# A change to a kernel

A Trainium2 kernel in Tile. Each change is traced through the code before it is run; then its result is given, and at the end why.

## The inputs

The reference program's inputs, by name, type and shape:

~~~text
x: float32 [2, 2048, 512]
ctx_1024: float32 [2, 77, 512]
mask_BxS2_ff1: float32 [2, 77]
g_xattn: float32 [2]
g_ffn: float32 [2]
L0_xattn_Wq: float32 [512, 512]
L0_xattn_bq: float32 [512]
L0_xattn_Wk: float32 [512, 512]
L0_xattn_bk: float32 [512]
L0_xattn_Wv: float32 [512, 512]
L0_xattn_bv: float32 [512]
L0_xattn_Wo: float32 [512, 512]
L0_xattn_bo: float32 [512]
L0_ffn_rhs: float32 [512, 512]
L1_xattn_Wq: float32 [1024, 512]
L1_xattn_Wk: float32 [1024, 512]
L1_xattn_Wv: float32 [1024, 512]
L1_xattn_Wo: float32 [512, 1024]
L1_xattn_bo: float32 [512]
L1_ffn_prototypes: float32 [32, 512]
L1_ffn_B: float32 [32, 16, 512]
L1_ffn_A: float32 [32, 512, 16]
L1_ffn_bias: float32 [32, 512]
L1_ffn_temp: float32 []
~~~

## The kernel

This version passes the check below. Parts that the changes do not touch are left out, as marked.

~~~python
import math
from contextlib import ExitStack
import numpy as np
import concourse.bacc as bacc
import concourse.bass as bass
import concourse.tile as tile
from concourse import bass_isa, bass_utils, mybir
from concourse._compat import with_exitstack
F16 = mybir.dt.float16
F32 = mybir.dt.float32
I32 = mybir.dt.int32
AF = mybir.ActivationFunctionType
ALU = mybir.AluOpType
AX = mybir.AxisListType
PSUM = bass.MemoryType.PSUM
DRAM = bass.MemoryType.DRAM
P = 128
D = 512
NB = 2
T = 2048
S = 77
H = 16
FL = H * S
NBLK = 10
FLP = NBLK * P
LO = FLP - P
MID = LO + FLP - FL
NT = NB * T // P
TPB = T // P
NE = 32
EPS = 1e-5
MAGIC = 12582912.0
LN15 = 15.0 * math.log(2.0)
BIG = 32768.0
G1 = [(0, 6), (6, 12), (12, 16)]
def blk_heads(b):
    lo = b * P
    hi = min(lo + P, FL) - 1
    return lo // S, hi // S + 1
def blk_rows(b):
    return min(P, FL - b * P)
class Clock:
    HOP = 0.0
    slack, infl = 0.0, 1.0
    SAME = {"PE": 0.0, "DVE": 0.127, "ACT": 0.143, "POOL": 0.096, "DMA": 0.0}
    OTHER = {"PE": 0.2, "DVE": 0.15, "ACT": 0.15, "POOL": 0.09, "DMA": 0.0}
    def __init__(self):
        self.free = {e: [[0.0, 1e9]] for e in ("PE", "DVE", "ACT", "POOL", "PORT")}
        self.acc, self.end, self.prog, self.warm, self.floor, self.dmas = {}, 0.0, [], 3.4, 0.0, []
        self.ops, self.last, self.log = [], [], []
    @staticmethod
    def span(ap):
        d = list(ap.ap)
        size = 2 if ap.dtype == F16 else 4
        off, p0, p1 = ap.offset, 0, 1
        if ap.space != DRAM:
            row, n = d.pop(0)
            p0, off = divmod(off, row)
            p1 = p0 + n
        return ap.tensor.name, off * size, (off + sum((n - 1) * s for s, n in d) + 1) * size, p0, p1
    def busy(self, t):
        return max([a[4] for q in self.acc.get(t.tensor.name, ()) for a in q], default=0.0)
    def when(self, ap):
        n, lo, hi, p0, p1 = self.span(ap)
        return max([a[4] for q in self.acc.get(n, ()) for a in q if lo < a[1] and hi > a[0]], default=0.0)
# ... lines 66 to 79 left out
    def spans(self, me, reads, writes):
        rd, wr = [self.span(v) for v in reads], [self.span(v) for v in writes]
        return rd, [(wr[0][0], 0, 2048, 0, P)] if me == "PE" else wr
    def probe(self, stages, reads, writes):
        eng, cost, port = stages[0]
        t = self.ready(eng, *self.spans(eng, reads, writes))
        return self.fit(self.free, eng, t, cost, port)[1] + cost
# ... lines 87 to 100 left out
    def seek(gaps, t, cost):
        i = len(gaps) - 1
        while i and gaps[i - 1][1] >= t + cost:
            i -= 1
        while max(gaps[i][0], t) + cost > gaps[i][1]:
            i += 1
        return i, max(gaps[i][0], t)
    def fit(self, free, me, t, cost, port):
        while True:
            i, f = self.seek(free[me], t, cost)
            if not port:
                return [(me, i)], f
            j, g = self.seek(free["PORT"], f, cost)
            if g <= f:
                return [(me, i), ("PORT", j)], f
            t = g
    @staticmethod
    def take(gaps, i, first, cost):
        s, e = gaps[i]
        gaps[i : i + 1] = [g for g in ([s, first], [first + cost, e]) if g[1] - g[0] > 0.03]
# ... lines 121 to 167 left out
    def refine(self, rounds):
# ... lines 169 to 171 left out
        for i, (_, deps) in enumerate(self.ops):
# ... lines 173 to 177 left out
        for _ in range(rounds):
# ... lines 179 to 184 left out
        return best
    def add(self, fn, stages, reads, writes, order, alts=None):
        alts = [([(e, c * (1.0 if e == "PE" else self.infl), g) for e, c, g in s], late, f)
                for s, late, f in alts or [(stages, 0.0, fn)]]
# ... lines 189 to 221 left out
def _cols(ap):
    n = 1
    for s in ap.shape[1:]:
        n *= s
    return n
class Engine:
    def __init__(self, e, name, clock):
        self.e, self.name, self.clock = e, name, clock
    def __getattr__(self, op):
        f = getattr(self.e, op)
        def call(*a, **k):
            outs, ins = self.parts(a, k)
            self.clock.add(lambda: f(*a, **k), self.stages(op, outs, ins, ALU.pow in a), ins, outs, self.name)
        return call
    @staticmethod
    def parts(a, k):
        aps = [v for v in a if hasattr(v, "tensor")]
        kws = {n: v for n, v in k.items() if hasattr(v, "tensor")}
        outs = [kws.pop(n) for n in ("out", "accum_out") if n in kws]
        if "out" not in k and aps:
            outs.insert(0, aps.pop(0))
        return outs, aps + list(kws.values())
    def stages(self, op, outs, ins, power=False):
        o = outs[0]
        n = _cols(o)
        if "dma" in op:
            tr = "transpose" in op
            b = n * o.shape[0] * (2 if o.dtype == F16 else 4)
            return [("HWDGE", 0.62 if tr else 0.45, 0.65),
                    ("DMA", 0.875e-3 * n if tr else b / 360e3, 0.95 + self.clock.slack)]
        nm = self.name
        if nm == "PE":
            return [(nm, max((4 if ins[0].dtype == F32 else 1) * n * 0.4167e-3 + 0.0037, 0.027), 0.0)]
        ni = max([n] + [_cols(v) for v in ins])
        ptr = sum(1 for v in ins[1:] if _cols(v) == 1)
        ps = any(v.space == PSUM for v in ins)
        if nm == "ACT":
            return [(nm, 0.095 + ni * 0.833e-3 + 0.093 * (ptr + (len(outs) > 1)) - 0.045 * ps, 0.0)]
        inner = [v for v in ins if v.space != PSUM and _cols(v) > 1]
        if nm == "DVE":
            c, two = 1.04e-3, o.space != PSUM and not ps and n > 1
            fast = op in ("tensor_copy", "tensor_scalar")
# ... lines 264 to 277 left out
def first_of(choices, *a):
    alts = []
    for e, op, late in choices:
        outs, ins = e.parts(a, {})
        st = e.stages(op, outs, ins)
        alts.append((st, late, lambda f=getattr(e.e, op): f(*a)))
    c = e.clock
    best = min(range(len(alts)), key=lambda i: c.probe(alts[i][0], ins, outs) + alts[i][1] * alts[i][0][0][1])
    st, late, fn = alts.pop(best)
    alts.insert(0, (st, late, fn))
    c.add(fn, st, ins, outs, choices[best][0].name, alts)
@with_exitstack
def flamingo(ctx: ExitStack, tc: tile.TileContext, I, out):
    nc = tc.nc
    opt = dict(first=(11, 10, 4, 4, 3),carve=('uuuu', 'utt'),bufs=(11, 12, 4, 5, 4, 2),pol=(9, 0, 0.2, 0, -0.5),pr=(10, 0, 5, 5, 0, 0, 0, 0),keep=5,bias=(1,0.6,1),win=-1,bonus=(0, 0, 0, -2),load='wk0 wv0 wk1_0 wq0 wk1_1 wo0 rhs wv1_1 wq1_1 wq1_0 wv1_0 wo1_0 wo1_1 At Bt',l1=1,res=(0, 1),ref=2,lat=(.05,.1,1),whole=(6,1,1,0,0))
    opt.update(I.get("_opt", {}))
    ck = Clock()
    ck.HOP, ck.slack, ck.infl = opt.get("lat", (0.18, 0.0, 1.0))
    V, SC, G, PE, SY = (Engine(e, n, ck) for e, n in (
        (nc.vector, "DVE"), (nc.scalar, "ACT"), (nc.gpsimd, "POOL"), (nc.tensor, "PE"), (nc.sync, "SP")))
    bias_ = opt.get("bias", (0.0, 0.0, 0.0))
    def tt(*a):
        first_of(((V, "tensor_tensor", bias_[0]), (G, "tensor_tensor", 0.0)), *a)
    def cpy(*a):
        first_of(((V, "tensor_copy", bias_[1]), (SC, "copy", 0.0)), *a)
    def zero(t):
        first_of(((V, "memset", bias_[2]), (G, "memset", 0.0)), t, 0.0)
    cp = ctx.enter_context(tc.tile_pool(name="cp", bufs=1))
    pp = ctx.enter_context(tc.tile_pool(name="pp", bufs=1))
    dr = ctx.enter_context(tc.tile_pool(name="dr", bufs=1, space=DRAM))
    psp = ctx.enter_context(tc.tile_pool(name="psp", bufs=1, space=PSUM))
    banks = [psp.tile([P, 512], F32, tag=f"bank{i}", name=f"bank{i}") for i in range(8)]
    dvb = banks.pop()
    def ct(name, shape, dt=F32):
        return cp.tile(shape, dt, tag=name, name=name)
    def mm(but=None):
        t = min((b for b in banks if b is not but), key=ck.busy)
        banks.remove(t)
        banks.append(t)
        return t
    slots = {}
    def slot_pool(tag, shape, dt, n):
        slots[tag] = {"free": [], "shape": shape, "dt": dt, "left": n, "n": 0}
    def acq(tag, keep=0):
        r = slots[tag]
        while r["left"] + len(r["free"]) <= keep:
            yield False
        if r["left"]:
            r["left"] -= 1
            r["n"] += 1
            t = cp.tile(r["shape"], r["dt"], tag=f"{tag}_{r['n']}", name=f"{tag}_{r['n']}")
            if tag == "pp":
                V.memset(t[:, FL:], 0.0)
            return t
        t = min(r["free"], key=ck.when)
        r["free"] = [q for q in r["free"] if q is not t]
        return t
    def rel(tag, t):
        slots[tag]["free"].append(t)
    def carve(t, tags):
        flat = t.rearrange("p a n -> p (a n)")
        o = 0
        for g in tags:
            g = {"u": "u", "E": "E", "p": "pp", "t": "pt"}[g]
            n = {"u": D, "E": FL, "pp": FLP // 2, "pt": FLP // 2}[g]
            v = flat[:, o : o + n]
            o += n
            if g == "pp":
                v = f16v(v)
                V.memset(v[:, FL:], 0.0)
            elif g == "pt":
                v = f16v(v).rearrange("p (a n) -> p a n", n=P)
            rel(g, v)
    def until(*names):
        while not all(sw.get(n) for n in names):
            yield False
    def f16v(t):
        return t.bitcast(F16)
    nx, nu, ne, npp, npt, nw = opt.get("bufs", (10, 17, 4, 4, 6, 4))
    n1 = opt.get("first", (10, 8, 4, 2, 2))
    for tag, shape, dt, n in (("x", [P, D], F32, n1[0]), ("u", [P, D], F32, n1[1]), ("E", [P, FL], F32, n1[2]),
                              ("pp", [P, FLP], F16, n1[3]), ("pt", [P, NBLK, P], F16, n1[4]),
                              ("W", [P, 4, D], F32, nw)):
        slot_pool(tag, shape, dt, n)
    def split(h, l, src, scale):
        SC.activation(h, src, AF.Copy, scale=scale)
        V.scalar_tensor_tensor(l, src, scale, h, ALU.mult, ALU.subtract)
# ... lines 365 to 372 left out
    unmagic = ct("unmagic", [P, 1])
    V.memset(unmagic, -MAGIC)
    mx = ct("mx", [P, 18 + P])
    V.memset(mx, 0.0)
    ipad = pp.tile([P, 320], F16, tag="ipad", name="ipad")
    V.memset(ipad, 0.0)
    G.affine_select(out=ipad[:, 96:224], in_=ipad[:, 96:224], compare_op=ALU.not_equal, fill=1.0,
                    base=0, pattern=[[-1, P]], channel_multiplier=1)
    eye = pp.tile([P, P], F32, tag="eye", name="eye")
    V.tensor_copy(eye, ipad[:, 96:224])
    ctxT = pp.tile([P, 4, NB, S], F32, tag="ctxT", name="ctxT")
    SY.dma_start(out=ctxT, in_=I["ctxT"].rearrange("(k p) b s -> p k b s", p=P))
    cols = ct("cols", [P, 16])
    SY.dma_start(out=cols, in_=I["cols"])
    bq, bk, bv, bo1 = (cols[:, i : i + 4] for i in range(0, 16, 4))
    row = pp.tile([P, D + NB * S + 5], F32, tag="row", name="row")
    mk = row[:, D : D + NB * S].rearrange("p (b s) -> p b s", b=NB)
    gv = row[:, D + NB * S : D + NB * S + 4]
    tmpb = row[:, D + NB * S + 4 :]
    def absmax(c0, src):
        n = len(src.shape) - 1
        V.tensor_reduce(mx[: src.shape[0], c0 : c0 + 1], src, (AX.X, AX.XY, AX.XYZ)[n - 1],
                        ALU.max, apply_absolute_value=True)
    def norm2(c0, src, junk=None):
        n = _cols(src)
        j = None
        if junk is None:
            j = yield from acq("E")
            junk = f16v(j)
        jv = junk[: src.shape[0], :n]
        if len(src.shape) == 3:
            jv = jv.rearrange("p (a b) -> p a b", a=src.shape[1])
        c = mx[: src.shape[0], c0 : c0 + 1]
        SC.activation(jv, src, AF.Square, accum_out=c)
        G.tensor_tensor(c, c, phalf[: src.shape[0], :1], ALU.pow)
        if j is not None:
            rel("E", j)
        yield True
    def gmax(name, c0, c1):
        k = c1 - c0
        am = ct(name, [P, k])
        cb = ct(name + "_r", [8, P])
        ps = mm()
        PE.transpose(ps[:, :P], mx[:, c0 : c0 + P], eye)
        V.tensor_reduce(cb[:k, :1], ps[:k, :P], AX.X, ALU.max)
        V.tensor_copy(cb[:k, 1:], cb[:k, :1].broadcast_to([k, P - 1]))
        ps = mm()
        PE.transpose(ps[:, :k], cb[:k, :], eye[:k, :k])
        V.tensor_scalar(am, ps[:, :k], 1e-15, None, ALU.max)
        return am
    def pow2_of(name, am):
        k = am.shape[-1]
        e = ct(name + "_e", [P, k])
        V.tensor_scalar(e.bitcast(I32), am.bitcast(I32), 0x7F800000, None, ALU.bitwise_and)
        s = ct(name + "_s", [P, k])
        V.reciprocal(s, e)
        V.tensor_scalar(s, s, 8192.0, None, ALU.mult)
        return s
    def bound(name, am, add=None):
        t = ct(name, [P, 1])
        V.tensor_tensor(t, am[:, 1:2], am[:, 2:3], ALU.max)
        V.tensor_scalar(t, t, am[:, 0:1], 64.0, ALU.mult, ALU.mult)
        if add is not None:
            V.tensor_tensor(t, t, add, ALU.add)
        V.tensor_scalar(t, t, 1e-15, None, ALU.max)
        return pow2_of(name + "2", t)
    W = {}
    A = ct("A", [P, 4, 2, FL], F16)
    U = ct("U", [P, NBLK, 2, D], F16)
    BB = ct("BB", [P, 4, 2, D], F16)
    AA = ct("AA", [P, 4, 2, D], F16)
    Bh, Bl, Ah, Al = BB[:, :, 0], BB[:, :, 1], AA[:, :, 0], AA[:, :, 1]
    def w32(t):
        return t.bitcast(F32).rearrange("p (k n) -> p k n", k=4)
# ... lines 447 to 464 left out
            def at(k):
                q = slots[k]
                return 0.0 if q["left"] else min([ck.when(t) for t in q["free"]], default=1e9)
# ... lines 468 to 480 left out
    def early_over():
        while not sw.get("late") or len(slots["Wu"]["free"]) < 2:
            yield False
    def wget(n):
        while n not in W:
            yield False
        return W[n]
    def wrel(n):
        rel(wtag[n], W.pop(n))
    def proj(wt, evac):
        for m2 in range(2):
            ps = mm()
            for m in range(2):
                mo = 2 * m2 + m
                o = ps[:, m * NB * S : (m + 1) * NB * S]
                for k in range(4):
                    PE.matmul(o, wt[:, k, mo * P : (mo + 1) * P], ctxT[:, k].rearrange("p b s -> p (b s)"),
                              start=(k == 0), stop=(k == 3))
            evac(m2, ps)
            yield True
    def evac_bias(dst, bias):
        def f(m2, ps):
            for m in range(2):
                mo = 2 * m2 + m
                SC.activation(dst[:, mo, :], ps[:, m * NB * S : (m + 1) * NB * S], AF.Identity,
                              bias=bias[:, mo : mo + 1])
        return f
    kst = ct("kst", [P, H, S], F16)
    v0 = ct("v0", [P, 2, NBLK, 96], F16)
    v0f = ct("v0f", [P, D], F16)
    wq0h = ct("wq0h", [P, 4, D], F16)
    wq0l = ct("wq0l", [P, 4, D], F16)
    wo0h = ct("wo0h", [P, 4, D], F16)
    wo0l = ct("wo0l", [P, 4, D], F16)
    c0 = ct("c0", [P, 1])
    c1 = ct("c1", [P, 1])
    kf = pp.tile([P, 4, NB * S], F32, tag="kf", name="kf")
    vf = pp.tile([P, 4, NB * S], F32, tag="vf", name="vf")
    kst1_d = dr.tile([P, H, S], F16, tag="kst_d", name="kst_d")
    kb_d = dr.tile([2, H, S], F16, tag="kb_d", name="kb_d")
    v01_d = dr.tile([P, 2 * NBLK * 96], F16, tag="v0_d", name="v0_d")
    v0f1_d = dr.tile([P, D], F16, tag="v0f_d", name="v0f_d")
    A1_d = dr.tile([P, 8, FL], F16, tag="A_d", name="A_d")
    U1_d = dr.tile([4, 2, P, FLP], F16, tag="U_d", name="U_d")
    S_ = {}
    tg = ct("tg", [P, 4])
    cf = ct("cf", [P, 1])
    gb0 = ct("gb0", [P, D])
    anyv = ct("anyv", [P, NB])
    sKb = ct("sKb", [P, NB])
    sBb = ct("sBb", [P, NB])
    def build_k(b, dst):
        t = yield from acq("E")
        hl = f16v(t)[:, : 8 * S].rearrange("p (a g s) -> p a g s", a=2, g=4)
        split(hl[:, 0], hl[:, 1], kf[:, :, b * S : (b + 1) * S], sKb[:, b : b + 1])
        m = kst[96:] if b == 0 else f16v(t)[96:, 8 * S : 8 * S + FL].rearrange("p (h s) -> p h s", s=S)
        cpy(m, mk[96:, b, :].unsqueeze(1).broadcast_to([32, H, S]))
        for i, a in enumerate((0, 1, 0)):
            for j in range(4):
                d = dst[32 * i : 32 * i + 32].rearrange("p (g j) s -> p g j s", j=4)
                SY.dma_start(out=d[:, :, j, :], in_=hl[32 * j : 32 * j + 32, a])
        yield True
        yield from until("bsel", "q")
        ps2 = mm(), mm()
        bl = f16v(t)[:4, 8 * S + FL : 16 * S + FL].rearrange("p (a g s) -> p a g s", a=2, g=4)
        for g2, ps in enumerate(ps2):
            for g in range(2):
                PE.matmul(ps[:4, g * S : (g + 1) * S], bsel[:, 2 * g2 + g, :], kf[:, 2 * g2 + g, b * S : (b + 1) * S],
                          start=True, stop=True)
            gs = slice(2 * g2, 2 * g2 + 2)
            split(bl[:, 0, gs], bl[:, 1, gs], ps[:4, : 2 * S].rearrange("p (g s) -> p g s", g=2), sBb[:4, b : b + 1])
        d = (kb_d if b == 0 else dst[96:98]).rearrange("a (g j) s -> j a g s", j=4)
        for a in range(2):
            SY.dma_start(out=d[:, a], in_=bl[:, a])
        if b == 0:
            SY.dma_start(out=dst[96:98], in_=kb_d)
        else:
            SY.dma_start(out=dst[98:], in_=m[2:])
        rel("E", t)
        yield True
    def prepK():
        w = yield from wget("wk0")
        yield from proj(w, evac_bias(kf, bk))
        wrel("wk0")
        absmax(0, kf)
        yield True
        S_["K"] = pow2_of("sK", gmax("amK", 0, 1))
        yield from until("row")
        V.tensor_scalar(sKb, anyv, S_["K"], None, ALU.mult)
        sw["kf"] = True
        yield from build_k(0, kst)
        sw["k"] = True
# ... lines 573 to 591 left out
    def prepQ():
# ... lines 593 to 603 left out
        V.tensor_scalar(sBb, anyv, c0, 1.0 / (512.0 * BIG), ALU.mult, ALU.mult)
        V.reciprocal(c0, c0)
        V.tensor_scalar(c0, c0, 512.0 * 32.0 ** -0.5, None, ALU.mult)
        sw["c0"] = True
        split(wq0h, wq0l, w, sWq)
        yield True
        wrel("wq0")
        sw["q"] = True
    def build_v(b, v0, v0f):
        for hl in range(2):
            vs = yield from acq("E")
            vbd = f16v(vs)[:, : 4 * 564].rearrange("p (g n) -> p g n", g=4)
            zero(vbd)
            for j in range(4):
                r = slice(32 * j, 32 * j + 32)
                c = slice(128 + j * S, 128 + (j + 1) * S)
                src = vf[r, :, b * S : (b + 1) * S]
                SC.activation(vbd[r, :, c], src, AF.Copy, scale=S_["V"][r, :])
                if hl:
                    V.scalar_tensor_tensor(vbd[r, :, c], src, S_["V"][r, :], vbd[r, :, c],
                                           ALU.mult, ALU.subtract)
            yield True
            for half in range(2):
                ps = mm()
                for q in range(5):
                    k = half * 5 + q
                    h0, h1 = blk_heads(k)
                    o = ps[:, q * 96 : q * 96 + 96]
                    gs = sorted({h // 4 for h in range(h0, h1)})
                    for i, g in enumerate(gs):
                        w0 = 128 + 128 * k - 308 * g
                        st = 96 - 32 * (4 * g - h0)
                        PE.matmul(o, vbd[:, g, w0 : w0 + 128], ipad[:, st : st + 96],
                                  start=(i == 0), stop=(i == len(gs) - 1))
                cpy(v0[:, hl, half * 5 : half * 5 + 5, :],
                        ps[:, :480].rearrange("p (q n) -> p q n", n=96))
                yield True
            rel("E", vs)
        V.memset(v0f, 0.0)
        h0, h1 = blk_heads(0)
        SC.copy(v0f[:, : (h1 - h0) * 32], v0[:, 0, 0, : (h1 - h0) * 32])
    def prepV():
        w = yield from wget("wv0")
        yield from proj(w, evac_bias(vf, bv))
        wrel("wv0")
        absmax(2, vf)
        yield True
        w = yield from wget("wo0")
        yield from norm2(3, w, wo0h.rearrange("p k n -> p (k n)"))
        yield True
        s1 = pow2_of("s1", gmax("am1", 2, 4))
        S_["V"], sWo = s1[:, 0:1], s1[:, 1:2]
        yield from until("row")
        V.tensor_tensor(c1, s1[:, 0:1], sWo, ALU.mult)
        V.reciprocal(c1, c1)
        V.tensor_tensor(c1, c1, tg[:, 0:1], ALU.mult)
        yield from build_v(0, v0, v0f)
        sw["v"] = True
        split(wo0h, wo0l, w, sWo)
        wrel("wo0")
        sw["o"] = True
        yield True
    def prep0b():
        yield from build_k(1, kst1_d)
        vs = yield from acq("E")
        v01 = f16v(vs)[:, : 2 * NBLK * 96].rearrange("p (a k n) -> p a k n", a=2, k=NBLK)
        fs = yield from acq("u")
        v0f1 = f16v(fs)[:, :D]
        yield from build_v(1, v01, v0f1)
        SY.dma_start(out=v01_d, in_=f16v(vs)[:, : 2 * NBLK * 96])
        SY.dma_start(out=v0f1_d, in_=v0f1)
        rel("E", vs)
        rel("u", fs)
        sw["0b"] = True
        yield True
    rsb = ct("rsb", [P, D])
# ... lines 680 to 685 left out
        ps = mm()
        for k in range(4):
            PE.transpose(ps[:, k * P : (k + 1) * P], rmx[:, k * P : (k + 1) * P], eye)
        sc = ct("rsc", [P, 2, 4])
# ... lines 690 to 710 left out
        sw["R"] = True
    c3 = ct("c3", [P, 1])
    c4 = ct("c4", [P, 1])
    def heads_of(kt):
        return kt.rearrange("p (m r s) -> p m r s", m=8, r=2)
    def compact(name):
        return pp.tile([P, 8, S], F32, tag=name, name=name)
    def pairs():
        kt = yield from acq("E")
        zero(kt)
        return kt
    def evac_heads(kt, kc, i):
        def f(m2, ps):
            p4 = ps[:, : 4 * S].rearrange("p (m b s) -> p m b s", m=2, b=2)
            mo = 4 * i + 2 * m2
            for r in range(2):
                rs = slice(64 * r, 64 * r + 64)
                cpy(heads_of(kt)[rs, mo : mo + 2, r, :], p4[rs, :, 0, :])
            cpy(kc[:, mo : mo + 2, :], p4[:, :, 1, :])
        return f
    def norm_heads(c0, c1, kt, kc, junk=None):
        yield from norm2(c0, kt, junk)
        yield from norm2(c1, kc, junk)
        V.tensor_tensor(mx[:, c0 : c0 + 1], mx[:, c0 : c0 + 1], mx[:, c1 : c1 + 1], ALU.max)
    def fold(ps, wof, m, kt, h0, h1):
        for pr in range(h0 // 2, h1 // 2):
            PE.matmul(ps[:, (2 * pr - h0) * S : (2 * pr - h0 + 2) * S], wof(pr)[:, m * P : (m + 1) * P],
                      kt[:, 2 * pr * S : 2 * (pr + 1) * S], start=True, stop=True)
    def prepA():
        yield from wget("wk1_0")
        kt = yield from pairs()
        kc = compact("k1")
        for i in range(2):
            w = yield from wget(f"wk1_{i}")
            yield from proj(w, evac_heads(kt, kc, i))
            wrel(f"wk1_{i}")
        yield from norm_heads(4, 7, kt, kc, A[:, 0].rearrange("p a n -> p (a n)"))
        yield True
        wq1 = []
        for i in range(2):
            w = yield from wget(f"wq1_{i}")
            yield from norm2(5 + i, w, A[:, 1 + i].rearrange("p a n -> p (a n)"))
            wq1.append(w)
            yield True
        sA = bound("sA", gmax("am2", 4, 7))
        S_["A"], S_["k1"] = sA, kc
        V.reciprocal(c3, sA)
        V.tensor_scalar(c3, c3, 2.0 ** -14, None, ALU.mult)
        yield True
        for h0, h1 in G1:
            for ki in range(4):
                ps = mm()
                fold(ps, lambda pr: wq1[pr // 4][:, pr % 4, :], ki, kt, h0, h1)
                split(A[:, ki, 0, h0 * S : h1 * S], A[:, ki, 1, h0 * S : h1 * S], ps[:, : (h1 - h0) * S], sA)
                yield True
        rel("E", kt)
        wrel("wq1_0")
        wrel("wq1_1")
        sw["A"] = True
    def prepU():
        yield from wget("wv1_0")
        kt = yield from pairs()
        kc = compact("v1")
        for i in range(2):
            w = yield from wget(f"wv1_{i}")
            yield from proj(w, evac_heads(kt, kc, i))
            wrel(f"wv1_{i}")
        yield from norm_heads(8, 16, kt, kc)
        absmax(11, bo1)
        yield True
        wo1 = []
        for i in range(2):
            w = yield from wget(f"wo1_{i}")
            yield from norm2(9 + i, w)
            wo1.append(w)
            yield True
        am3 = gmax("am3", 8, 12)
        sU = bound("sU", am3, am3[:, 3:4])
        S_["U"], S_["v1"] = sU, kc
        V.reciprocal(c4, sU)
        V.tensor_scalar(c4, c4, tg[:, 1:2], 2.0 ** -15, ALU.mult, ALU.mult)
        yield True
        yield from early_over()
        for m in range(4):
            hl = []
            for a in range(2):
                t = yield from acq("pp", 1 - a)
                hl.append(t)
            for h0, h1 in G1:
                ps = mm()
                fold(ps, lambda pr: wo1[pr // 4][:, pr % 4, :], m, kt, h0, h1)
                if h0 == 0:
                    V.tensor_scalar(ps[:, :S], ps[:, :S], bo1[:, m : m + 1], None, ALU.add)
                cs = slice(h0 * S, h1 * S)
                split(hl[0][:, cs], hl[1][:, cs], ps[:, : (h1 - h0) * S], sU)
                yield True
            cpy(hl[0][:, FL:], hl[0][:, LO:MID])
            cpy(hl[1][:, FL : 2 * FL - MID], hl[0][:, MID:FL])
            for a in range(2):
                SY.dma_start_transpose(U[:, :, a, m * P : (m + 1) * P], hl[a])
                rel("pp", hl[a])
            yield True
        rel("E", kt)
        wrel("wo1_0")
        wrel("wo1_1")
        sw["U"] = True
    def prep1b():
        kt = yield from pairs()
        for src, kc, sc, bias in ((I["wq1"], S_["k1"], S_["A"], None), (I["wo1T"], S_["v1"], S_["U"], bo1)):
            for r in range(2):
                rs = slice(64 * r, 64 * r + 64)
                cpy(heads_of(kt)[rs, :, r, :], kc[rs])
            yield True
            for pr in range(8):
                w = yield from acq("u")
                SY.dma_start(out=w, in_=src[pr * P : (pr + 1) * P, :])
                yield True
                c2 = slice(2 * pr * S, 2 * (pr + 1) * S)
                st = yield from acq("pp")
                sv = st[:, :FL].rearrange("p (m a n) -> p m a n", m=4, a=2)
                for m2 in range(2):
                    ps = mm()
                    for j in range(2):
                        m = 2 * m2 + j
                        o = ps[:, 2 * j * S : 2 * (j + 1) * S]
                        PE.matmul(o, w[:, m * P : (m + 1) * P], kt[:, c2], start=True, stop=True)
                        if bias is not None and pr == 0:
                            V.tensor_scalar(o[:, :S], o[:, :S], bias[:, m : m + 1], None, ALU.add)
                    ms = slice(2 * m2, 2 * m2 + 2)
                    split(sv[:, ms, 0, :], sv[:, ms, 1, :],
                          ps[:, : 4 * S].rearrange("p (k n) -> p k n", k=2), sc)
                    yield True
                rel("u", w)
                d = A1_d[:, :, c2] if bias is None else U1_d[:, :, :, c2].rearrange("m a p n -> p (m a) n")
                SY.dma_start(out=d, in_=sv.rearrange("p m a n -> p (m a) n"))
                if bias is not None and pr == 7:
                    c = FL - 2 * S
                    for a, t0, s0, s1 in ((0, FL, LO, MID), (1, FL, MID, FL), (1, 2 * FL - MID, MID, MID + FLP + MID - 2 * FL)):
                        SY.dma_start(out=U1_d[:, a, :, t0 : t0 + s1 - s0].rearrange("m p n -> p m n"),
                                     in_=sv[:, :, 0, s0 - c : s1 - c])
                rel("pp", st)
                yield True
        rel("E", kt)
        sw["1b"] = True
    mph = ct("mph", [P, 4, NE], F16)
    mpl = ct("mpl", [P, 4, NE], F16)
# ... lines 857 to 863 left out
    def prepM():
        ms = yield from acq("u")
        mp = ms[:, : 4 * NE].rearrange("p (k n) -> p k n", k=4)
        SY.dma_start(out=mp, in_=I["protoT"].rearrange("(k p) n -> p k n", p=P))
# ... lines 868 to 871 left out
        ones = pp.tile([P, P], F32, tag="ones", name="ones")
# ... lines 873 to 907 left out
        SC.activation(bst, bs, AF.Copy, scale=s4[:96, 3:4])
# ... lines 909 to 911 left out
        ps = mm()
# ... lines 913 to 923 left out
        sw["M"] = True
    x_t, small, ph = {}, {}, {}
    def sml(c, lo, hi):
        n = x_t[c].tensor.name
        if n not in small:
            small[n] = cp.tile([P, 168], F32, tag=f"s_{n}", name=f"s_{n}")
        return small[n][:, lo:hi]
    where_ = {}
    def pst(c, lo, hi):
        n = x_t[c].tensor.name
        i = where_.setdefault(n, len(where_))
        assert i < 12
        return dvb[:, 17 * i + lo : 17 * i + hi]
# ... lines 937 to 953 left out
        hl = yield from acq("u")
# ... lines 955 to 965 left out
    def probs_T(E, pack):
# ... lines 967 to 987 left out
        return PTh, PTl
    def softmax(E3, o, h0, h1, raw, nm, su, scale, shift):
        o3 = o.rearrange("p (h s) -> p h s", s=S)
        V.tensor_reduce(raw[:, h0:h1], o3, AX.X, ALU.max, negate=True)
        V.tensor_scalar(nm[:, h0:h1], raw[:, h0:h1], scale, shift, ALU.mult, ALU.add)
        for h in range(h0, h1):
            SC.activation(E3[:, h, :], o3[:, h - h0, :], AF.Exp, bias=nm[:, h : h + 1],
                          scale=scale, accum_out=su[:, h : h + 1])
    def mm12(ps, xv, wh, wl, stop=True):
        n = 0
        for x0, w_ in ((0, wh), (0, wl), (4, wh)):
            for k in range(4):
                PE.matmul(ps, xv[:, x0 + k, :], w_(k), start=(n == 0), stop=stop and n == 11)
                n += 1
    def L0(c):
# ... lines 1003 to 1011 left out
        ps = mm()
# ... lines 1013 to 1029 left out
        if c == TPB:
            while done["L0"] < TPB or not sw.get("0b"):
                yield False
            SY.dma_start(out=kst, in_=kst1_d)
            SY.dma_start(out=v0.rearrange("p a k n -> p (a k n)"), in_=v01_d)
            SY.dma_start(out=v0f, in_=v0f1_d)
            sw["L0"] = True
        while c > TPB and not sw.get("L0"):
            yield False
        yield from until("k")
        E = yield from acq("E", 0 if sw.get("U") else opt.get("res", (0, 0))[0])
        E3 = E.rearrange("p (h s) -> p h s", s=S)
        raw, nm, su = pst(c, 0, 16), sml(c, 32, 48), sml(c, 48, 64)
        for h0, h1 in G1:
# ... lines 1044 to 1055 left out
        on = yield from acq("u")
        ps = mm()
        n = 0
        for p_, v_ in ((PTh, 0), (PTh, 1), (PTl, 0)):
            for k in range(NBLK):
                h0, h1 = blk_heads(k)
                r = blk_rows(k)
                if n == 0:
                    PE.matmul(ps, p_[:, 0, :], v0f, start=True, stop=False)
                else:
                    PE.matmul(ps[:, h0 * 32 : h1 * 32], p_[:r, k, :],
                              v0[:r, v_, k, : (h1 - h0) * 32], start=False, stop=(n == 3 * NBLK - 1))
                n += 1
        rel("pt", PTh)
        rel("pt", PTl)
# ... lines 1071 to 1077 left out
        ps = mm()
# ... lines 1079 to 1086 left out
        V.tensor_reduce(am, xn, AX.X, ALU.max, apply_absolute_value=True)
# ... lines 1088 to 1091 left out
        SC.activation(xn, xn, AF.Identity, bias=magic, scale=iv)
        yield True
        hl = yield from acq("u")
        h = f16v(hl)[:, :D]
        SC.activation(h, xn, AF.Identity, bias=unmagic)
# ... lines 1097 to 1104 left out
        ps = mm()
# ... lines 1106 to 1112 left out
    def L1(c):
# ... lines 1114 to 1130 left out
        E = yield from acq("E", 0 if sw.get("U") else opt.get("res", (0, 0))[0])
        E3 = E.rearrange("p (h s) -> p h s", s=S)
        raw, nm, su = pst(c, 0, 16), sml(c, 32, 48), sml(c, 48, 64)
        for h0, h1 in G1:
# ... lines 1135 to 1148 left out
        ps = mm()
        banks.pop()
        for i, (p_, u_) in enumerate(((PTh, 0), (PTh, 1), (PTl, 0))):
# ... lines 1152 to 1163 left out
    def M1(c):
# ... lines 1165 to 1175 left out
        ps = mm()
# ... lines 1177 to 1183 left out
        V.max(wp[:, :8], nd)
        dd = sml(c, 12, 14)
        G.tensor_scalar(dd, m8[:, 0:2], -1.0, None, ALU.mult)
        G.tensor_tensor(dd, dd, phalf, ALU.pow)
        V.tensor_copy(top[:, 0:2], wp[:, 0:2])
        t = sml(c, 96, 128)
        V.match_replace(t, top, nd, 1.0)
        yield True
        e = sml(c, 14, 15)
        V.tensor_scalar(e, dd[:, 0:1], dd[:, 1:2], None, ALU.subtract)
        SC.activation(e, e, AF.Exp, scale=rt)
        r = sml(c, 15, 16)
        V.tensor_scalar(r, e, 1.0, None, ALU.add)
        V.reciprocal(r, r)
        V.tensor_scalar(e, e, r, None, ALU.mult)
        w = sml(c, 128, 160)
        V.tensor_scalar(n0, nd, m8[:, 0:1], r, ALU.is_equal, ALU.mult)
        V.tensor_scalar(wp, n0, e, None, ALU.max)
        V.scalar_tensor_tensor(w, t, 0.0, wp, ALU.is_gt, ALU.mult)
        yield True
        hw = yield from acq("u")
        ps = mm()
        mm12(ps, xv, lambda k: Bh[:, k, :], lambda k: Bl[:, k, :])
        rel("u", xT)
# ... lines 1208 to 1216 left out
        ps = mm()
# ... lines 1218 to 1223 left out
        SY.dma_start(out=out[b, r * P : (r + 1) * P, :], in_=xt)
        rel("x", x_t.pop(c))
        yield True
    def chain(c):
        while done["x"] != c:
            yield False
        xt = yield from acq("x")
        done["x"] += 1
        b, r = divmod(c, TPB)
        SY.dma_start(out=xt, in_=I["x"][b, r * P : (r + 1) * P, :])
        x_t[c] = xt
        yield True
        for i, f in enumerate((L0, F0, L1, M1)):
            ph[c] = i
            yield from f(c)
    def grow(dst):
        for i, t_ in enumerate(("x", "u", "E", "pp", "pt")):
            slots[t_]["left"] += dst[i] - size[i]
            size[i] = dst[i]
    def more():
        yield from until("loaded")
        cv = opt.get("carve", ("uuuu", "uuuu", "ppt", "ttt"))
        for i in range(nw):
            t = yield from acq("W")
            carve(t, cv[i])
        yield from until("M", "A", "U")
        grow(opt.get("mid", size))
        yield from until("1b")
        carve(S_["k1"], opt.get("c1", "u"))
        carve(S_["v1"], opt.get("c2", "u"))
        grow((nx, nu, ne, npp, npt))
    def second():
        yield from until("M")
        yield from prep0b()
        yield from prep1b()
    size = list(n1)
    def where(g):
        o = []
        while g is not None:
            o.append(f"{g.__name__}:{g.gi_frame.f_lineno}")
            g = g.gi_yieldfrom
        return o
    nch = opt.get("nch") or NT
    stg, late, age, urge, end = opt.get("pol", (9.0, 0.0, 0.5, 0.0, 0.0))
    pr = opt.get("pr", (0,) * 9)
# ... lines 1269 to 1272 left out
    bonus = opt.get("bonus", (0.0, 0.0, 0.0, 0.0))
    blocked, now, marks, fin = [], 0.0, {}, {}
    steps, win = {}, opt.get("win", 1.0)
    def step(j):
        return (j[2].__name__, j[3])
    def est(j):
        t = j[0] + (j[1] if j[2].__name__ != "chain" else 0.0)
        eng, cost = steps.get(step(j), ("", 0.0))
        for s, e in ck.free.get(eng, ()):
            if max(s, t) + cost <= e:
                return max(s, t)
        return t
    def key(j):
        if j[2].__name__ != "chain":
            return j[0] + j[1]
        return j[0] - bonus[ph.get(j[1], 0)] + (age if len(jobs) + len(blocked) > nx else end) * j[1]
    tab = opt.get("tab")
    span_ = {}
    def ident(j):
        return (j[2].__name__, j[1] if j[2].__name__ == "chain" else 0, j[3])
# ... lines 1293 to 1299 left out
        def prio(e, j):
            if j[2].__name__ != "chain":
                return (-1000.0, e)
            a_ = age if len(jobs) + len(blocked) > nx else end
            return (a_ * j[1] - bonus[ph.get(j[1], 0)], e)
# ... lines 1305 to 1359 left out
    for t, _, fn in sorted(prog, key=lambda q: q[:2]):
# ... lines 1361 to 1363 left out
def build(shapes, nch=None, opt=None):
    nc = bacc.Bacc("TRN2", target_bir_lowering=False, num_devices=1)
    I = {n: nc.dram_tensor(n + "_dram", list(s), F32, kind="ExternalInput").ap() for n, s in shapes.items()}
    I["_opt"] = dict(opt or {}, nch=nch)
    out = nc.dram_tensor("out_0_dram", [NB, T, D], F32, kind="ExternalOutput").ap()
    with tile.TileContext(nc, auto_bufs=True, schedule_with_timeline_sim=True) as tc:
        flamingo(tc, I, out)
    nc.finalize()
    return nc
# ... lines 1373 to 1396 left out
def kernel(**inputs):
    a = lay(inputs)
    nc = build({k: v.shape for k, v in a.items()})
    r = bass_utils.run_bass_kernel_spmd(nc, [{k + "_dram": v for k, v in a.items()}], core_ids=[0])
    return r.results[0]["out_0_dram"]
~~~

## The check

Each version is built for the chip and then run in the instruction-level simulator with its race detector on. The run must end, and the outputs must be finite and agree with the reference within bounds. A version can fail by a data race, a semaphore race, a deadlock, NaN or inf, wrong values, a read of memory that it has not written, or a refusal by the build. The simulator fills memory that was never written with NaN and refuses most reads of bytes that still belong to an earlier tile. Tile gives a tile its slot at its first write; tiles of one tag take their slots in the order in which the code first writes them, while other ready work may be reordered; a deadlock over slots is found when the kernel is built.

## Change 1, to the kernel above

~~~diff
--- before.py
+++ after.py
@@ -251,7 +251,8 @@
                     ("DMA", 0.875e-3 * n if tr else b / 360e3, 0.95 + self.clock.slack)]
         nm = self.name
         if nm == "PE":
-            return [(nm, max((4 if ins[0].dtype == F32 else 1) * n * 0.4167e-3 + 0.0037, 0.027), 0.0)]
+            half = ins[0].dtype == F32 and ins[1].shape[0] == 64
+            return [(nm, max((2 if half else 4 if ins[0].dtype == F32 else 1) * n * 0.4167e-3 + 0.0037, 0.027), 0.0)]
         ni = max([n] + [_cols(v) for v in ins])
         ptr = sum(1 for v in ins[1:] if _cols(v) == 1)
         ps = any(v.space == PSUM for v in ins)
@@ -289,7 +290,7 @@
 @with_exitstack
 def flamingo(ctx: ExitStack, tc: tile.TileContext, I, out):
     nc = tc.nc
-    opt = dict(first=(11, 10, 4, 4, 3),carve=('uuuu', 'utt'),bufs=(11, 12, 4, 5, 4, 2),pol=(9, 0, 0.2, 0, -0.5),pr=(10, 0, 5, 5, 0, 0, 0, 0),keep=5,bias=(1,0.6,1),win=-1,bonus=(0, 0, 0, -2),load='wk0 wv0 wk1_0 wq0 wk1_1 wo0 rhs wv1_1 wq1_1 wq1_0 wv1_0 wo1_0 wo1_1 At Bt',l1=1,res=(0, 1),ref=2,lat=(.05,.1,1),whole=(6,1,1,0,0))
+    opt = dict(first=(11, 10, 3, 4, 3),carve=('uuuu', 'utt'),bufs=(11, 11, 4, 5, 4, 2),pol=(9, 0, 0.2, 0, -0.5),pr=(10, 0, 5, 5, 0, 0, 0, 0),keep=5,bias=(1,0.6,1),win=-1,bonus=(0, 0, 0, -2),load='wk0 wv0 wk1_0 wq0 wk1_1 wo0 rhs wv1_1 wq1_1 wq1_0 wv1_0 wo1_0 wo1_1 At Bt',l1=1,res=(0, 1),ref=2,lat=(.05,.1,1),whole=(6,1,1,0,0))
     opt.update(I.get("_opt", {}))
     ck = Clock()
     ck.HOP, ck.slack, ck.infl = opt.get("lat", (0.18, 0.0, 1.0))
@@ -373,6 +374,7 @@
     unmagic = ct("unmagic", [P, 1])
     V.memset(unmagic, -MAGIC)
     mx = ct("mx", [P, 18 + P])
+    cb = ct("cb", [8, P])
     V.memset(mx, 0.0)
     ipad = pp.tile([P, 320], F16, tag="ipad", name="ipad")
     V.memset(ipad, 0.0)
@@ -411,7 +413,6 @@
     def gmax(name, c0, c1):
         k = c1 - c0
         am = ct(name, [P, k])
-        cb = ct(name + "_r", [8, P])
         ps = mm()
         PE.transpose(ps[:, :P], mx[:, c0 : c0 + P], eye)
         V.tensor_reduce(cb[:k, :1], ps[:k, :P], AX.X, ALU.max)
@@ -507,7 +508,6 @@
         return f
     kst = ct("kst", [P, H, S], F16)
     v0 = ct("v0", [P, 2, NBLK, 96], F16)
-    v0f = ct("v0f", [P, D], F16)
     wq0h = ct("wq0h", [P, 4, D], F16)
     wq0l = ct("wq0l", [P, 4, D], F16)
     wo0h = ct("wo0h", [P, 4, D], F16)
@@ -519,7 +519,6 @@
     kst1_d = dr.tile([P, H, S], F16, tag="kst_d", name="kst_d")
     kb_d = dr.tile([2, H, S], F16, tag="kb_d", name="kb_d")
     v01_d = dr.tile([P, 2 * NBLK * 96], F16, tag="v0_d", name="v0_d")
-    v0f1_d = dr.tile([P, D], F16, tag="v0f_d", name="v0f_d")
     A1_d = dr.tile([P, 8, FL], F16, tag="A_d", name="A_d")
     U1_d = dr.tile([4, 2, P, FLP], F16, tag="U_d", name="U_d")
     S_ = {}
@@ -609,7 +608,7 @@
         yield True
         wrel("wq0")
         sw["q"] = True
-    def build_v(b, v0, v0f):
+    def build_v(b, v0):
         for hl in range(2):
             vs = yield from acq("E")
             vbd = f16v(vs)[:, : 4 * 564].rearrange("p (g n) -> p g n", g=4)
@@ -639,9 +638,6 @@
                         ps[:, :480].rearrange("p (q n) -> p q n", n=96))
                 yield True
             rel("E", vs)
-        V.memset(v0f, 0.0)
-        h0, h1 = blk_heads(0)
-        SC.copy(v0f[:, : (h1 - h0) * 32], v0[:, 0, 0, : (h1 - h0) * 32])
     def prepV():
         w = yield from wget("wv0")
         yield from proj(w, evac_bias(vf, bv))
@@ -657,7 +653,7 @@
         V.tensor_tensor(c1, s1[:, 0:1], sWo, ALU.mult)
         V.reciprocal(c1, c1)
         V.tensor_tensor(c1, c1, tg[:, 0:1], ALU.mult)
-        yield from build_v(0, v0, v0f)
+        yield from build_v(0, v0)
         sw["v"] = True
         split(wo0h, wo0l, w, sWo)
         wrel("wo0")
@@ -667,13 +663,9 @@
         yield from build_k(1, kst1_d)
         vs = yield from acq("E")
         v01 = f16v(vs)[:, : 2 * NBLK * 96].rearrange("p (a k n) -> p a k n", a=2, k=NBLK)
-        fs = yield from acq("u")
-        v0f1 = f16v(fs)[:, :D]
-        yield from build_v(1, v01, v0f1)
+        yield from build_v(1, v01)
         SY.dma_start(out=v01_d, in_=f16v(vs)[:, : 2 * NBLK * 96])
-        SY.dma_start(out=v0f1_d, in_=v0f1)
         rel("E", vs)
-        rel("u", fs)
         sw["0b"] = True
         yield True
     rsb = ct("rsb", [P, D])
@@ -711,40 +703,35 @@
         sw["R"] = True
     c3 = ct("c3", [P, 1])
     c4 = ct("c4", [P, 1])
-    def heads_of(kt):
-        return kt.rearrange("p (m r s) -> p m r s", m=8, r=2)
     def compact(name):
-        return pp.tile([P, 8, S], F32, tag=name, name=name)
-    def pairs():
-        kt = yield from acq("E")
-        zero(kt)
-        return kt
-    def evac_heads(kt, kc, i):
+        return pp.tile([P, NB, 8, S], F32, tag=name, name=name)
+    def evac_heads(kc, i):
         def f(m2, ps):
-            p4 = ps[:, : 4 * S].rearrange("p (m b s) -> p m b s", m=2, b=2)
             mo = 4 * i + 2 * m2
-            for r in range(2):
-                rs = slice(64 * r, 64 * r + 64)
-                cpy(heads_of(kt)[rs, mo : mo + 2, r, :], p4[rs, :, 0, :])
-            cpy(kc[:, mo : mo + 2, :], p4[:, :, 1, :])
+            cpy(kc[:, :, mo : mo + 2, :], ps[:, : 4 * S].rearrange("p (m b s) -> p b m s", m=2, b=2))
         return f
-    def norm_heads(c0, c1, kt, kc, junk=None):
-        yield from norm2(c0, kt, junk)
-        yield from norm2(c1, kc, junk)
-        V.tensor_tensor(mx[:, c0 : c0 + 1], mx[:, c0 : c0 + 1], mx[:, c1 : c1 + 1], ALU.max)
-    def fold(ps, wof, m, kt, h0, h1):
-        for pr in range(h0 // 2, h1 // 2):
-            PE.matmul(ps[:, (2 * pr - h0) * S : (2 * pr - h0 + 2) * S], wof(pr)[:, m * P : (m + 1) * P],
-                      kt[:, 2 * pr * S : 2 * (pr + 1) * S], start=True, stop=True)
+    def fold(wof, kc, b, prs, ms):
+        a = mm()
+        ps2 = a, mm(a)
+        o = 0
+        for m in ms:
+            for pr in prs:
+                for r in range(2):
+                    rs = slice(64 * r, 64 * r + 64)
+                    PE.matmul(ps2[r][:, o : o + S], wof(pr)[rs, m * P : (m + 1) * P], kc[rs, b, pr, :],
+                              start=True, stop=True)
+                o += S
+        return [ps[:, :o] for ps in ps2]
+    def head2(t, pr0, n, r):
+        return t[:, 2 * pr0 * S : 2 * (pr0 + n) * S].rearrange("p (m r s) -> p m r s", m=n, r=2)[:, :, r, :]
     def prepA():
         yield from wget("wk1_0")
-        kt = yield from pairs()
         kc = compact("k1")
         for i in range(2):
             w = yield from wget(f"wk1_{i}")
-            yield from proj(w, evac_heads(kt, kc, i))
+            yield from proj(w, evac_heads(kc, i))
             wrel(f"wk1_{i}")
-        yield from norm_heads(4, 7, kt, kc, A[:, 0].rearrange("p a n -> p (a n)"))
+        yield from norm2(4, kc.rearrange("p b m s -> p (b m s)"), A[:, 0].rearrange("p a n -> p (a n)"))
         yield True
         wq1 = []
         for i in range(2):
@@ -757,25 +744,24 @@
         V.reciprocal(c3, sA)
         V.tensor_scalar(c3, c3, 2.0 ** -14, None, ALU.mult)
         yield True
-        for h0, h1 in G1:
+        for i in range(2):
             for ki in range(4):
-                ps = mm()
-                fold(ps, lambda pr: wq1[pr // 4][:, pr % 4, :], ki, kt, h0, h1)
-                split(A[:, ki, 0, h0 * S : h1 * S], A[:, ki, 1, h0 * S : h1 * S], ps[:, : (h1 - h0) * S], sA)
+                ps2 = fold(lambda pr: wq1[pr // 4][:, pr % 4, :], kc, 0, range(4 * i, 4 * i + 4), (ki,))
+                for r, ps in enumerate(ps2):
+                    split(head2(A[:, ki, 0], 4 * i, 4, r), head2(A[:, ki, 1], 4 * i, 4, r),
+                          ps.rearrange("p (m s) -> p m s", s=S), sA)
                 yield True
-        rel("E", kt)
         wrel("wq1_0")
         wrel("wq1_1")
         sw["A"] = True
     def prepU():
         yield from wget("wv1_0")
-        kt = yield from pairs()
         kc = compact("v1")
         for i in range(2):
             w = yield from wget(f"wv1_{i}")
-            yield from proj(w, evac_heads(kt, kc, i))
+            yield from proj(w, evac_heads(kc, i))
             wrel(f"wv1_{i}")
-        yield from norm_heads(8, 16, kt, kc)
+        yield from norm2(8, kc.rearrange("p b m s -> p (b m s)"))
         absmax(11, bo1)
         yield True
         wo1 = []
@@ -796,13 +782,13 @@
             for a in range(2):
                 t = yield from acq("pp", 1 - a)
                 hl.append(t)
-            for h0, h1 in G1:
-                ps = mm()
-                fold(ps, lambda pr: wo1[pr // 4][:, pr % 4, :], m, kt, h0, h1)
-                if h0 == 0:
-                    V.tensor_scalar(ps[:, :S], ps[:, :S], bo1[:, m : m + 1], None, ALU.add)
-                cs = slice(h0 * S, h1 * S)
-                split(hl[0][:, cs], hl[1][:, cs], ps[:, : (h1 - h0) * S], sU)
+            for i in range(2):
+                ps2 = fold(lambda pr: wo1[pr // 4][:, pr % 4, :], kc, 0, range(4 * i, 4 * i + 4), (m,))
+                if i == 0:
+                    V.tensor_scalar(ps2[0][:, :S], ps2[0][:, :S], bo1[:, m : m + 1], None, ALU.add)
+                for r, ps in enumerate(ps2):
+                    split(head2(hl[0], 4 * i, 4, r), head2(hl[1], 4 * i, 4, r),
+                          ps.rearrange("p (m s) -> p m s", s=S), sU)
                 yield True
             cpy(hl[0][:, FL:], hl[0][:, LO:MID])
             cpy(hl[1][:, FL : 2 * FL - MID], hl[0][:, MID:FL])
@@ -810,17 +796,11 @@
                 SY.dma_start_transpose(U[:, :, a, m * P : (m + 1) * P], hl[a])
                 rel("pp", hl[a])
             yield True
-        rel("E", kt)
         wrel("wo1_0")
         wrel("wo1_1")
         sw["U"] = True
     def prep1b():
-        kt = yield from pairs()
         for src, kc, sc, bias in ((I["wq1"], S_["k1"], S_["A"], None), (I["wo1T"], S_["v1"], S_["U"], bo1)):
-            for r in range(2):
-                rs = slice(64 * r, 64 * r + 64)
-                cpy(heads_of(kt)[rs, :, r, :], kc[rs])
-            yield True
             for pr in range(8):
                 w = yield from acq("u")
                 SY.dma_start(out=w, in_=src[pr * P : (pr + 1) * P, :])
@@ -828,18 +808,15 @@
                 c2 = slice(2 * pr * S, 2 * (pr + 1) * S)
                 st = yield from acq("pp")
                 sv = st[:, :FL].rearrange("p (m a n) -> p m a n", m=4, a=2)
-                for m2 in range(2):
-                    ps = mm()
-                    for j in range(2):
-                        m = 2 * m2 + j
-                        o = ps[:, 2 * j * S : 2 * (j + 1) * S]
-                        PE.matmul(o, w[:, m * P : (m + 1) * P], kt[:, c2], start=True, stop=True)
-                        if bias is not None and pr == 0:
-                            V.tensor_scalar(o[:, :S], o[:, :S], bias[:, m : m + 1], None, ALU.add)
-                    ms = slice(2 * m2, 2 * m2 + 2)
-                    split(sv[:, ms, 0, :], sv[:, ms, 1, :],
-                          ps[:, : 4 * S].rearrange("p (k n) -> p k n", k=2), sc)
-                    yield True
+                ps2 = fold(lambda _: w, kc, 1, (pr,), range(4))
+                if bias is not None and pr == 0:
+                    for m in range(4):
+                        o = ps2[0][:, m * S : (m + 1) * S]
+                        V.tensor_scalar(o, o, bias[:, m : m + 1], None, ALU.add)
+                for r, ps in enumerate(ps2):
+                    rs = slice(r * S, (r + 1) * S)
+                    split(sv[:, :, 0, rs], sv[:, :, 1, rs], ps.rearrange("p (m s) -> p m s", s=S), sc)
+                yield True
                 rel("u", w)
                 d = A1_d[:, :, c2] if bias is None else U1_d[:, :, :, c2].rearrange("m a p n -> p (m a) n")
                 SY.dma_start(out=d, in_=sv.rearrange("p m a n -> p (m a) n"))
@@ -850,7 +827,6 @@
                                      in_=sv[:, :, 0, s0 - c : s1 - c])
                 rel("pp", st)
                 yield True
-        rel("E", kt)
         sw["1b"] = True
     mph = ct("mph", [P, 4, NE], F16)
     mpl = ct("mpl", [P, 4, NE], F16)
@@ -926,7 +902,7 @@
     def sml(c, lo, hi):
         n = x_t[c].tensor.name
         if n not in small:
-            small[n] = cp.tile([P, 168], F32, tag=f"s_{n}", name=f"s_{n}")
+            small[n] = cp.tile([P, 128], F32, tag=f"s_{n}", name=f"s_{n}")
         return small[n][:, lo:hi]
     where_ = {}
     def pst(c, lo, hi):
@@ -1032,7 +1008,6 @@
                 yield False
             SY.dma_start(out=kst, in_=kst1_d)
             SY.dma_start(out=v0.rearrange("p a k n -> p (a k n)"), in_=v01_d)
-            SY.dma_start(out=v0f, in_=v0f1_d)
             sw["L0"] = True
         while c > TPB and not sw.get("L0"):
             yield False
@@ -1060,11 +1035,8 @@
             for k in range(NBLK):
                 h0, h1 = blk_heads(k)
                 r = blk_rows(k)
-                if n == 0:
-                    PE.matmul(ps, p_[:, 0, :], v0f, start=True, stop=False)
-                else:
-                    PE.matmul(ps[:, h0 * 32 : h1 * 32], p_[:r, k, :],
-                              v0[:r, v_, k, : (h1 - h0) * 32], start=False, stop=(n == 3 * NBLK - 1))
+                PE.matmul(ps[:, h0 * 32 : h1 * 32], p_[:r, k, :], v0[:r, v_, k, : (h1 - h0) * 32],
+                          start=(n == 0), stop=(n == 3 * NBLK - 1), skip_group_check=True)
                 n += 1
         rel("pt", PTh)
         rel("pt", PTl)
@@ -1186,7 +1158,7 @@
         G.tensor_scalar(dd, m8[:, 0:2], -1.0, None, ALU.mult)
         G.tensor_tensor(dd, dd, phalf, ALU.pow)
         V.tensor_copy(top[:, 0:2], wp[:, 0:2])
-        t = sml(c, 96, 128)
+        t = sml(c, 64, 96)
         V.match_replace(t, top, nd, 1.0)
         yield True
         e = sml(c, 14, 15)
@@ -1196,7 +1168,7 @@
         V.tensor_scalar(r, e, 1.0, None, ALU.add)
         V.reciprocal(r, r)
         V.tensor_scalar(e, e, r, None, ALU.mult)
-        w = sml(c, 128, 160)
+        w = sml(c, 96, 128)
         V.tensor_scalar(n0, nd, m8[:, 0:1], r, ALU.is_equal, ALU.mult)
         V.tensor_scalar(wp, n0, e, None, ALU.max)
         V.scalar_tensor_tensor(w, t, 0.0, wp, ALU.is_gt, ALU.mult)
@@ -1247,10 +1219,12 @@
             t = yield from acq("W")
             carve(t, cv[i])
         yield from until("M", "A", "U")
+        carve(S_["k1"][:, 0], opt.get("c1", "u"))
+        carve(S_["v1"][:, 0], opt.get("c2", "u"))
         grow(opt.get("mid", size))
         yield from until("1b")
-        carve(S_["k1"], opt.get("c1", "u"))
-        carve(S_["v1"], opt.get("c2", "u"))
+        carve(S_["k1"][:, 1], opt.get("c1", "u"))
+        carve(S_["v1"][:, 1], opt.get("c2", "u"))
         grow((nx, nu, ne, npp, npt))
     def second():
         yield from until("M")
~~~

### Trace

1. The diff, in order.
- `stages`: modelled PE cost for a 64-row fp32 matmul; no data.
- `opt`: first E 4→3, final u 12→11.
- `cb`: one [8,128] tile replaces one per `gmax` call.
- `v0f`, `v0f1_d`, their memset, copy and DMAs are removed.
- `compact`: [P,8,S] becomes [P,2,8,S]; the block-diagonal `kt` (tag E) is gone from `prepA`, `prepU`, `prep1b`.
- `evac_heads`: one 3-free-dim copy. Norms: one `norm2` over both batches.
- `fold`: 64-row matmuls into two banks; `head2` views place the results.
- `sml`: 168→128 words; `t` to 64:96, `w` to 96:128.
- `L0`: the first PV matmul writes only its heads, with `skip_group_check=True`.
- `more`: carves `k1`/`v1` half by half.

2. Cost model. For `PE.matmul(o, lhsT, rhs)`, `parts` gives ins = [lhsT, rhs], so `ins[1].shape[0]` is the contraction size. Transposes pass two inputs as well. Only predicted times and hence emission order and the choices of engine, bank and slot made from them move; `spans` still takes a PE write as bytes 0..2048 of its bank.

3. Shared `cb`. Each `gmax` reduces into `cb[:k,:1]`, copies into `cb[:k,1:]`, then transposes `cb[:k,:]`. k is 1 to 4 in the printed calls, under 8 rows. Could a later call overwrite it before the earlier transpose reads? `gmax` has no yield, and both the clock and Tile record the PE read against the next DVE write. All 128 columns of the k rows are written before the read.

4. `evac_heads`. `proj` leaves `ps` as (m, b, s) with m of 2, b of 2, s of 77. The view `"p (m b s) -> p b m s"` is [128,2,2,77], matching `kc[:, :, mo : mo + 2, :]`. First trip i=0, m2=0 writes pairs 0,1; last i=1, m2=1 writes pairs 6,7. All 2×8×77 words exist before the norm. Three free dims, one PSUM input, SBUF output: legal on DVE and ACT.

5. Norms. `kc` flattened is 1232 words, and the junk `A[:, 0]` has 2×1232 fp16, so `[:, :1232]` fits; an E slot viewed as fp16 has 2464. The statistic was the max of two batch norms and is now the root of their summed squares, never smaller and at most √2 larger. `bound` stays a bound, so the power-of-two scale moves by at most one binade, and `c3`, `c4` are reciprocals of that same scale. Columns 7 and 16 are unwritten now; `mx` is memset to 0, and `gmax("am2", 4, 7)` and `gmax("am3", 8, 12)` take maxima over columns still written.

6. `fold` arithmetic. Formerly `kt` was zero outside its head's half, so a 128-row product of pair pr gave heads 2pr and 2pr+1. Now `wof(pr)[rs,...]` against `kc[rs, b, pr, :]` contracts 64 rows and gives head 2pr+r in bank `ps2[r]`.
- `prepA` i=0, ki=0: pairs 0..3, o = 0,77,154,231, final 308. `head2(A[:, 0, 0], 0, 4, r)` is columns 0:616 seen as (4,2,77) at r, shape [128,4,77], as `ps`.
- Last, i=1: columns 616:1232, heads 8..15. All of A is covered.
- `prepU` fills `hl` 0:1232 likewise; bias goes on `ps2[0][:, :S]` at i=0, which is head 0.
- `prep1b`: one pair, m = 0..3, o = m·77. `sv[:, :, 0, rs]` is [128,4,77] in a 154-word row. Bias at pr=0 goes to `ps2[0]`, again head 0.

7. Do row tiles collide in PSUM? The two halves start at partitions 0 and 64, both legal row positions by the Trainium skill's TensorE page. The PSUM page says different row tiles writing one bank at the same time collide. Within one `fold`, r=0 writes only `a` and r=1 only `mm(a)`, which excludes `a`. Across folds a bank may change row tile; before that, `split` reads it on ACT and DVE, those reads wait on the old matmuls, and the new matmul waits on the reads. No bank goes from one row tile to another without a reader between. Each matmul has `start=True, stop=True`, so cleared bits damage no sum.

8. `L0` without `v0f`. Block 0 covers heads 0..1, columns 0:64, M=128, start=True. By the skill's PSUM page this clears bits over the whole 2 KiB bank in all four quadrants. k=1 has heads 1..3, columns 32:128: 32:64 adds, 64:128 overwrites. k=2 starts at column 96: 96:128 adds, 128:160 overwrites. k=9 has 80 rows, heads 14..15, columns 448:512. Every column is overwritten once and then added to, through n=29. Can k=2, disjoint from columns 0:64, pass the start matmul? Emission keeps them in sequence because a PE write spans the bank, and Tile keeps queue order for two TensorE accesses of one bank; MATMULs complete in order. `skip_group_check` is not a tensor, so `parts` ignores it and the call passes it on.

9. Removed `v0f` names: no printed line still uses them, nor `pairs`, `heads_of` or `norm_heads`. `build_v` has two arguments at both calls.

10. Carves. `S_["k1"][:, 0]` is [P,8,77]; `carve` flattens it to 616 and takes 512 words. Batch 0 is read only in `prepA` and `prepU`, both ended by `until("M", "A", "U")`. `prep1b` reads batch 1, which is carved after `"1b"`. Tile tracks overlaps inside the same tile.

11. Space, bytes per partition. Added: 2×2464 = 4928. Saved: u 2048, `v0f` 1024, `cb` at least 3×512 = 1536, `sml` 11×160 = 1760, in all 6368. Net −1440; the final E count is still 4.

12. Does E=3 starve anyone? `prepA`, `prepU` and `prep1b` no longer hold an E for long. `prep0b` holds one and `build_v` takes a second, which leaves a third. Formerly `prep1b` held one of 4, so three were left for the others. Chains waiting at `c == TPB` or on `"k"` wait before `acq("E")`. `probs_T` and the picker are left out, so its release order is not traceable.

13. `sml` overlap. Printed uses end at 64 apart from `t` and `w`, which now reach 64:96 and 96:128 and fit 128. `nd`, `n0`, `wp`, `top` and `m8` are defined in left-out lines; whether any sits in 64:96 or above 128 cannot be read. No printed line conflicts.

14. Weighing. No printed line yields a fault. The riskiest new access is the partial-column start matmul in `L0`, closed by the bank-wide bit clear and in-order PE writes; next are the 64-row matmuls, closed by `mm(a)` and the evacuations. What remains is the unseen `sml` users and slot supply with three E. The forecast is a pass.

Verdict before the run: it passes the check (chance of passing: 72 in 100).

### Result

The version passed the check. It also gave the right result on a Trainium2 chip.

## Why change 1 passed

A near version produced NaN or inf:

~~~text
NonfiniteError: pp_1_177 has 4083 nonfinite elements, 10.35663555194805%
~~~

From that version to this one:

~~~diff
--- before.py
+++ after.py
@@ -817,5 +817,5 @@
                     rs = slice(r * S, (r + 1) * S)
                     split(sv[:, :, 0, rs], sv[:, :, 1, rs], ps.rearrange("p (m s) -> p m s", s=S), sc)
-                    yield True
+                yield True
                 rel("u", w)
                 d = A1_d[:, :, c2] if bias is None else U1_d[:, :, :, c2].rearrange("m a p n -> p (m a) n")
~~~

The place most easily broken is `prep1b`. `fold` emits matmuls into two banks, and `mm()` reserves nothing: it takes the bank with the smallest `ck.busy`, moves it to the end of `banks`, and may hand it out again. So, unless the bank is taken out of `banks` (as `L1` does with `banks.pop()`), its contents are safe only while no other generator runs between the matmuls and the read.

Here the bias add and both `split` calls follow `fold` with no yield between, and `yield True` stands after the `for r` loop. `prepA` and `prepU` have the same shape.

The near version yields inside the loop, after the r=0 `split`, while `ps2[1]` is still unread. Another generator can then take that bank and write it, and the r=1 `split` reads foreign numbers, scaled by `sc` into fp16. The message fits: 4083 at 10.35663555194805% gives 39424 = 128 × 308, and 308 is 4 × 77, exactly one `sv[:, :, a, rs]` operand. Overflow in fp16 is the likely source of the nonfinites; which generator took the bank is not printed.

The old loop took one bank per `m2` and split it before its yield. The rule comes from the code; the semaphores order such accesses but cannot restore overwritten data.

The trace in hindsight. Step 7 comes nearest to the deciding point: it closes on `mm(a)` and on `split` reading each bank before reuse. It never says that this holds only because no yield stands between `fold` and the last `split`, nor that `mm()` reserves nothing; step 3 made that yield check for `gmax` alone. Step 8, which step 14 ranked riskiest, holds on recount: block 1 spans columns 32:128, block 2 spans 96:160, and n ends at 29. Steps 12 and 13 rested on left-out lines; the pass, and the right result on the chip, settle the supply of three E slots and the `sml` overlap for this input.

To carry over. When a change makes a coroutine hold two PSUM banks from an allocator that reserves nothing, check that every read of both banks is emitted before the next yield.
